# A change to a kernel

A Trainium2 kernel in raw Bass. Each change is traced through the code before it is run; then its result is given, and at the end why.

## The inputs

The reference program's inputs, by name, type and shape:

~~~text
L0_attn_hidden_states: float32 [4, 512, 128]
L0_attn_Wq: float32 [128, 128]
L0_attn_bq: float32 [128]
L0_attn_Wk: float32 [128, 128]
L0_attn_bk: float32 [128]
L0_attn_Wv: float32 [128, 128]
L0_attn_bv: float32 [128]
L0_attn_Wo: float32 [128, 128]
L0_attn_bo: float32 [128]
L0_attn_rel_emb: float32 [257, 8]
L0_attn_M: float32 [16, 8, 8]
L0_attn_z: float32 [16, 8]
L0_attn_gate_alpha: float32 []
L0_ffn_gate_w: float32 [128, 8]
L0_ffn_ew1: float32 [8, 128, 256]
L0_ffn_ew2: float32 [8, 128, 256]
L0_ffn_ew3: float32 [8, 256, 128]
L0_ffn_sw1: float32 [128, 256]
L0_ffn_sw2: float32 [128, 256]
L0_ffn_sw3: float32 [256, 128]
L1_attn_Wq_amp: float32 [128, 128]
L1_attn_Wk_amp: float32 [128, 128]
L1_attn_Wq_phi: float32 [128, 128]
L1_attn_Wk_phi: float32 [128, 128]
L1_attn_Wv: float32 [128, 128]
L1_attn_Wo: float32 [128, 128]
L1_attn_score_log_scale: float32 [16]
L1_ffn_gate_w: float32 [8, 128]
L1_ffn_w1: float32 [8, 128, 128]
L1_ffn_b1: float32 [8, 128]
L1_ffn_w2: float32 [8, 128, 128]
L1_ffn_b2: float32 [8, 128]
L1_ffn_w3: float32 [8, 128, 128]
L1_ffn_b3: float32 [8, 128]
L1_ffn_sw1: float32 [256, 128]
L1_ffn_sw2: float32 [256, 128]
L1_ffn_sw3: float32 [128, 256]
~~~

## The kernel

This version passes the check below. Parts that the changes do not touch are left out, as marked.

~~~python
from contextlib import ExitStack
from math import log, pi, sqrt
import numpy as np
import concourse.bass as bass
from concourse import mybir
F32 = mybir.dt.float32
BF16 = mybir.dt.bfloat16
ALU = mybir.AluOpType
ACT = mybir.ActivationFunctionType
AX = mybir.AxisListType
P = 128
B, S, D = 4, 512, 128
H, HD = 16, 8
T = S // P
E = 8
F0 = 256
HID = 128
REL = 128
NQ = 32
UQ = 64
NU = S // UQ
G2 = UQ // NQ
SLOTS = 6
ROWS = 2 * SLOTS * HD
Q_RUNS = ((0, 3), (3, 2), (5, 1))
K_RUNS = ((0, 3, 0), (3, 2, 1), (5, 1, 2))
RING = 14
TILE = H * UQ
NEG = -1e30
LN_EPS = 1e-5
X_GROUPS = (range(T - 1), range(T - 1, T))
B_H, B_U, B_O, B_PV, B_MISC, B_S = 0, 1, 2, 3, 4, 5
NSB = 3
AMP_BANK = (B_S + 2, B_MISC)
COLS_A = [("WqT", D), ("WkT", D), ("WvT", D), ("gate0", E), ("MZ", D + H), ("ident", P), ("idx", E),
# ... lines 36 to 38 left out
COLS_B = [("ew1", E * F0), ("ew2", E * F0), ("ew3", E * 2 * D)]
COLS_C = [("Wqa", D), ("Wka", D), ("Wqp", D), ("Wkp", D), ("Wv1", D), ("WoT1", D), ("gate1", E),
          ("tw1", E * HID), ("tw2", E * D), ("tw3", E * HID), ("tsw1", F0), ("tsw2", F0), ("tsw3", 2 * D)]
def ffn_banks(s):
    return (B_S + 2, B_MISC) if s < FFN_BEFORE and s % 2 else (B_H, B_U)
def offsets(cols):
    at, out = 0, {}
    for name, n in cols:
        out[name] = (at, n)
        at += n
    return out, at
OFF_A, NA = offsets(COLS_A)
OFF_B, NB = offsets(COLS_B)
OFF_C, NC = offsets(COLS_C)
SLOTS0 = NU * T
AT_MAX, AT_SUB, AT_EXP, AT_PV, AT_EVAC = 4, 7, 8, 9, 12
AT_NATURAL, AT_BACK, AT_OUT = 17, 18, 19
NSLOT0 = (NU - 2) * T + AT_OUT + 1
FFN_BEFORE = 10
ORDER1 = (1, 0)
PASS1_AT = {2: (3, 6, 8, 9), 3: (15, 18, 20, 21), 4: (28, 31, 33, 34)}
PASS2_AT = {6: (1, 3, 5), 7: (6, 8, 10)}
FFN_AT = {4: 10, 8: 11, 12: 12, 17: 13, 21: 14, 25: 15, 29: 16, 33: 17}
FFN_LAST = 33
AT_MIX = FFN_LAST + 5
def program(nc, x, wa, wb, wc, etab, out):
    ctx = ExitStack()
    with ctx:
        def sb(name, shape, dt=F32):
            return ctx.enter_context(nc.sbuf_tensor(name, shape, dt))
        def sem(name):
            s = ctx.enter_context(nc.semaphore(name))
            return s
        of_layer = ([], [])
        def sem0(name):
            s = sem(name)
            of_layer[0].append(s)
            return s
        def sem1(name):
            s = sem(name)
            of_layer[1].append(s)
            return s
        WA = sb("WA", [P, NA])
        WB = sb("WB", [P, NB])
        WC = sb("WC", [P, NC])
        def w(name, a=0, n=None):
            for off, t in ((OFF_A, WA), (OFF_B, WB), (OFF_C, WC)):
                if name in off:
                    at, width = off[name]
                    return t[:, at + a:at + a + (width if n is None else n)]
        ET = sb("ET", [P, 4 * P], BF16)
        QBD = sb("QBD", [P, H // 2, 2, S], BF16)
        KS = sb("KS", [P, 2, H // 2, S], BF16)
        QR = sb("QR", [P, H, S], BF16)
        KL = KS[:, :, :, :].rearrange("p a b s -> p (a b) s")
        QL = QR
        VP = sb("VP", [P, T, H, 32])
        RG = sb("RG", [P, RING * TILE])
        MB = sb("MB", [P, 2, TILE])
        X = sb("X", [P, T, D])
        XN = sb("XN", [P, T, D])
        XT = sb("XT", [P, S])
        G = sb("G", [P, T, D])
        TH = sb("TH", [P, S])
        AA = sb("AA", [P, S])
        HH = sb("HH", [P, 2, 2, S])
        ACC = sb("ACC", [P, T, D])
        SS = sb("SS", [P, T, D])
# ... lines 107 to 109 left out
        NM = sb("NM", [H * T, P])
        NR = sb("NR", [H * T, P])
        NMP = sb("NMP", [H * T, 3, P], BF16)
        CTX = sb("CTX", [P, 2, P])
        RDN = sb("RDN", [P, 4 * H])
        CN = sb("CN", [P, D])
        CT = sb("CT", [P, P])
        GBV = sb("GBV", [P, D])
        IDB = sb("IDB", [P, P], BF16)
        MKN = sb("MKN", [P, P], BF16)
        MKT = sb("MKT", [P, P], BF16)
# ... lines 121 to 129 left out
        WMK = sb("WMK", [P, T, 2 * E])
        WT = SS[0:2 * E, :, :].rearrange("p t d -> p (t d)")
        hb1 = sb("hb1", [P, E])
        def region(at, n, dt=F32):
            v = RG[:, at:at + n]
            return v if dt is F32 else v.bitcast(dt)
        F3 = region(0, 3 * S).rearrange("p (a s) -> p a s", a=3)
        R3 = region(3 * S, 3 * S).rearrange("p (a s) -> p a s", a=3)
        PARTS = region(6 * S, 9 * S // 2, BF16).rearrange("p (a c s) -> p a c s", a=3, c=3)
        QEO = region(11 * S, 3 * S, BF16).rearrange("p (a c s) -> p a c s", a=2, c=3)
        QMIN, QEX, SG, QMAX = (region((14 + i) * S, S) for i in range(4))
        NAB, EX, U1, C1, LNU, TP, ATP, SQ, RT = (region(2 * S * i, 2 * S).rearrange("p (t s) -> p t s", t=2) for i in range(9))
        SI, CO = (region((22 + 2 * i) * S, 2 * S).rearrange("p (t s) -> p t s", t=2) for i in range(2))
# ... lines 143 to 145 left out
        PCOL = (0, 512, 896, 1152)
        PH = 1280
        PL = region(0, 2 * 4 * PH).rearrange("p (b j n) -> p b j n", b=2, j=4)
        CT1 = region(20 * S, 2 * S).rearrange("p (a s) -> p a s", a=2)
        CN1 = region(22 * S, S).rearrange("p (t d) -> p t d", t=T)
        CTT = region(23 * S, S)
        XZ = region(24 * S, S).rearrange("p (t d) -> p t d", t=T)
        XS = region(26 * S, 2 * S).rearrange("p (a s) -> p a s", a=2)
        YT = G[:, :, :].rearrange("p t d -> p (t d)")
        C3 = (HH[:, 0, 0, :], ACC[:, :, :].rearrange("p t d -> p (t d)"))
        HE = HH[:, 0, 1, :]
        CC = HH[:, 1, :, :]
        MBE = MB[:, :, :].rearrange("p b (a s) -> p b a s", a=2)
        PS = ctx.enter_context(nc.psum_tensor("PS", [P, 8, 512], F32))
        def bank(i, n=512, a=0):
            return PS[:, i, a:a + n]
        d_q = nc.dram_tensor("d_q", [3, HD, H, S], BF16).ap()
        d_k = nc.dram_tensor("d_k", [2, SLOTS, HD, H, S], BF16).ap()
        d_e = nc.dram_tensor("d_e", [6, HD, H, S], BF16).ap()
        d_m = nc.dram_tensor("d_m", [2, H * G2, NQ], F32).ap()
        d_c = nc.dram_tensor("d_c", [2, 3, 2, HD, H, S], BF16).ap()
        d_n = nc.dram_tensor("d_n", [3, H * T, P], BF16).ap()
        d_w = nc.dram_tensor("d_w", [2 * E, S], F32).ap()
        d_t = nc.dram_tensor("d_t", [3, 2 * HD, 4 * P], BF16).ap()
# ... lines 170 to 197 left out
        ex_r, u_r, ln_r, amp_r, sq_r, msq_ps, rt_r, abs_r, cos_r, parts1, dc_out, l1_in = (
            sem1(n) for n in ("exp_abs", "one_plus", "ln", "amp", "amp_sq", "meansq_psum", "rms", "phase_abs",
                              "cos_sin", "parts1", "parts1_in_dram", "stacked1"))
        lge_r, lgx_r, wm_r, wt_ps, wt_r, dw_out, wb_in0, wb_in1, xs_r = (
            sem1(n) for n in ("l1_route_diff", "l1_route_exp", "weights1", "weights_psum", "weights_t", "weights_in_dram",
                              "expert_spread_even", "expert_spread_odd", "xs"))
        wb_in = (wb_in0, wb_in1)
        hu1_ps, th1_r, h1_r, fo1_ps, y_c, y_add, yt_ps, yn_r = (
            sem1(n) for n in ("hu1_psum", "tanh1", "hh1", "ffn1_psum", "expert_term", "y_added", "y_psum", "y_used"))
        s1_ps, s1_max, nmt_ps, nm_r, dn_out, nm_in = (
# ... lines 208 to 215 left out
        c1_r, lnsq_r, dc_q, he_r, c3_r, c3m_r, sig1_r, y1_r = (
            sem1(n) for n in ("softplus_rest", "ln_meansq", "q_parts1_in_dram", "hidden1", "gate1_rows", "gate1_masked", "sigmoid1", "silu1"))
        def from_layer0_to_1(eng, b):
            eng.sem_inc(s_l0_ended, 1)
            eng.wait_ge(s_l1_cleared, b + 1)
            eng.nop(nofuse=True)
        def end_sequence(eng, b):
            eng.sem_inc(s_ended, 1)
            eng.wait_ge(s_ended, (b + 1) * 5)
            eng.nop(nofuse=True)
        block = ctx.enter_context(nc.Block())
        @block.sync
        def _(sp):
# ... lines 229 to 243 left out
            with sp.Fori(0, B) as b:
# ... lines 245 to 286 left out
                for s in of_layer[0]:
                    sp.sem_clear(s)
                sp.wait_ge(wt_r, 1)
                sp.dma_start(d_w, WT[:, :]).then_inc(dw_out, 16)
                sp.wait_ge(dw_out, 16)
                def spread(e):
                    if e >= 2:
                        sp.wait_ge(c3m_r, e - 1)
                        sp.wait_ge(xs_r, e - 1)
                    for a in range(2):
                        sp.dma_start(MBE[:, e % 2, a, :], d_w[a * E + e:a * E + e + 1, :].to_broadcast([P, S])
                                     ).then_inc(wb_in[e % 2], 16)
                spread(0)
                spread(1)
                for n, t in enumerate(ORDER1):
# ... lines 302 to 305 left out
                for first, n, part in K_RUNS:
                    r = 2 * first * HD
                    sp.dma_start(KL[r:r + 2 * n * HD, :, :],
                                 d_c[1, part:part + 1].rearrange("c u d h s -> c (u d) (h s)")
                                 .to_broadcast([n, 2 * HD, H * S])).then_inc(l1_in, 16)
                sp.wait_ge(dc_q, 16)
                for first, n in Q_RUNS:
                    sp.dma_start(QL[2 * first * HD:2 * (first + n) * HD, :, :],
                                 d_c[0, 0:n].rearrange("c u d h s -> (c u d) h s")).then_inc(l1_in, 16)
                sp.dma_start(XN[:, :, :], x[bass.ds((b + 1) * S, S), :].rearrange("(t p) d -> p t d", p=P)).then_inc(x_next, 16)
                for e in range(2, 6):
                    spread(e)
                sp.wait_ge(nm_r, 1)
                sp.dma_start(d_n.rearrange("c r n -> r c n"), NMP[:, :, :]).then_inc(dn_out, 16)
                sp.wait_ge(dn_out, 16)
                sp.dma_start(QL[ROWS:ROWS + 3, :, :], d_n.rearrange("c (h t) n -> c h (t n)", h=H)).then_inc(nm_in, 16)
                spread(6)
                spread(7)
                sp.wait_ge(xo_r, 1)
                sp.dma_start(out[bass.ds(b * S, S), :].rearrange("(t p) d -> p t d", p=P), X[:, :, :]).then_inc(out_done, 16)
                end_sequence(sp, b)
            sp.wait_ge(out_done, 16 * (B + 1))
        @block.gpsimd
        def _(pool):
            nc.gpsimd.memset(QBD[:, :, :, :], 0.0).then_inc(s_pre_pool, 1)
            nc.gpsimd.memset(VP[:, :, :, :], 0.0).then_inc(s_pre_pool, 1)
            nc.gpsimd.memset(half[:, :], -0.5).then_inc(s_pre_pool, 1)
            pool.wait_ge(s_pre_pool, 3)
            v2 = VP[:, :, :, :].rearrange("p t (a two) c -> p (t a) two c", two=2)
            for two in range(2):
                nc.gpsimd.memset(v2[:, :, two, 16 + 8 * two:24 + 8 * two], 1.0).then_inc(s_pre_pool, 1)
            pool.wait_ge(s_pre_pool, 5)
            pool.wait_ge(first_norm, 1)
            nc.gpsimd.tensor_tensor(rs[:, :], ve[:, :], half[:, :], ALU.pow).then_inc(first_norm, 1)
            with pool.Fori(0, B) as b:
                nc.gpsimd.memset(QEO.rearrange("p a c s -> p (a c s)").bitcast(F32), 0.0).then_inc(qeo_zero, 1)
                pool.wait_ge(qeo_zero, 1)
                nc.gpsimd.memset(QR[ROWS:P, :, :].rearrange("p h s -> p (h s)").bitcast(F32), 0.0).then_inc(qr_zero, 1)
                pool.wait_ge(qr_zero, 1)
                pool.wait_ge(qk_sb, 2)
                nc.gpsimd.tensor_scalar(QMIN, F3[:, 0, :], 0.0, None, ALU.min).then_inc(qmin_ready, 1)
                nc.gpsimd.tensor_scalar(F3[:, 2, 0:S // 2], F3[:, 1, 0:S // 2], w("e_near"), None, ALU.add).then_inc(kf_ready, 1)
                nc.gpsimd.tensor_scalar(F3[:, 2, S // 2:S], F3[:, 1, S // 2:S], w("e_far"), None, ALU.add).then_inc(kf_ready, 1)
                pool.wait_ge(hi_ready, 3)
                nc.gpsimd.tensor_tensor(R3[:, 2, :], F3[:, 2, :], PARTS[:, 2, 0, :], ALU.subtract).then_inc(rest_ready, 1)
                pool.wait_ge(mid_ready, 2)
                nc.gpsimd.tensor_tensor(PARTS[:, 2, 2, :], R3[:, 2, :], PARTS[:, 2, 1, :], ALU.subtract).then_inc(kparts_ready, 1)
                nc.gpsimd.tensor_scalar(QMAX, F3[:, 0, :], 0.0, None, ALU.max).then_inc(qmax_ready, 1)
                pool.wait_ge(qexp_ready, 1)
                pool.wait_ge(qmax_ready, 1)
                nc.gpsimd.tensor_tensor(SG, QMAX, QEX, ALU.add).then_inc(sg_ready, 1)
                pool.wait_ge(gn_ready, 1)
                nc.gpsimd.tensor_tensor(G[:, :, :], G[:, :, :], GBV[:, None, :].to_broadcast([P, T, D]), ALU.add).then_inc(g_ready, 1)
                for u in range(NU):
                    pool.wait_ge(mb_in[u % 2], 16 * (u // 2 + 1))
                    for kb in range(1, T):
                        tile = region((T * u + kb) % RING * TILE, TILE)
                        pool.wait_ge(red_done, T * u + kb + 1)
                        nc.gpsimd.tensor_tensor(tile, tile, MB[:, u % 2, :], ALU.subtract).then_inc(sub_pool, 1)
                for n, tiles in enumerate(X_GROUPS):
                    a, z = tiles[0], tiles[-1] + 1
                    pool.wait_ge(var1, n + 1)
                    if n:
                        pool.wait_ge(rstd1, n)
                    nc.gpsimd.tensor_tensor(rs[:, a:z], ve[:, a:z], half[:, a:z], ALU.pow).then_inc(rstd1, 1)
                pool.wait_ge(xt1, 2)
                from_layer0_to_1(pool, b)
                def weighted(e):
                    pool.wait_ge(wb_in[e % 2], 32 * (e // 2 + 1))
                    if e >= 2:
                        pool.wait_ge(hu1_ps, 2 + e - 1)
                    nc.gpsimd.tensor_tensor(XS[:, e % 2, :], XT[:, :], MBE[:, e % 2, 0, :], ALU.mult).then_inc(xs_r, 1)
                def added(e):
                    pool.wait_ge(y_c, e + 1)
                    if e:
                        pool.wait_ge(y_add, e)
                    nc.gpsimd.tensor_tensor(YT[:, :], YT[:, :], CC[:, e % 2, :], ALU.add).then_inc(y_add, 1)
                def masked(e):
                    pool.wait_ge(c3_r, e + 1)
                    nc.gpsimd.tensor_tensor(C3[e % 2], C3[e % 2], MBE[:, e % 2, 1, :], ALU.mult).then_inc(c3m_r, 1)
                weighted(0)
                weighted(1)
                for e in range(E):
                    masked(e)
                    if e:
                        added(e - 1)
                    if e + 2 < E:
                        weighted(e + 2)
                added(E - 1)
                pool.wait_ge(var_next, 1)
                nc.gpsimd.tensor_tensor(rs[:, :], ve[:, :], half[:, :], ALU.pow).then_inc(rstd_next, 1)
                end_sequence(pool, b)
        @block.tensor
        def _(pe):
# ... lines 400 to 403 left out
            def transpose_tiles(done, src=XN, to=B_MISC):
                for t in range(T):
                    last = nc.tensor.transpose(bank(to, P, t * P), src[:, t, :], w("ident"))
                last.then_inc(done, 1)
            def transpose_group(n):
                pe.wait_ge(xn1, n + 1)
                for t in X_GROUPS[n]:
                    last = nc.tensor.transpose(bank(B_S + 2, P, t * P), XN[:, t, :], w("ident"))
                last.then_inc(xt_ps1, 1)
            def ffn_hidden(s):
                e, fi = s // 2, s % 2
                if s > FFN_BEFORE:
                    pe.wait_ge(hh_ready, s)
                elif s >= 2:
                    pe.wait_ge(hh_ready, s - 1)
                mm(bank(ffn_banks(s)[0]), w("sw1", fi * P, P) if e == 0 else w("ew1", (e - 1) * F0 + fi * P, P), XT[:, :],
                   start=True, stop=True)
            def ffn_gate(s):
                e, fi = s // 2, s % 2
                mm(bank(ffn_banks(s)[1]), w("sw2", fi * P, P) if e == 0 else w("ew2", (e - 1) * F0 + fi * P, P), XT[:, :],
                   start=True, stop=True).then_inc(hu_ps, 1)
# ... lines 425 to 437 left out
            def out_after(s):
                return s // 2 - 1 if s >= 2 and s % 2 == 0 else None
            def ffn_one(s):
                ffn_hidden(s)
                ffn_gate(s)
                if out_after(s) is not None:
                    ffn_out(out_after(s))
            def ffn_piece(i, second):
                if i in FFN_AT:
                    (ffn_gate if second else ffn_hidden)(FFN_AT[i])
                if i - 1 in FFN_AT and out_after(FFN_AT[i - 1]) is not None:
                    ffn_out(out_after(FFN_AT[i - 1]), range(2, T) if second else range(2))
                if i == FFN_LAST + 2 and second:
                    ffn_out(E)
# ... lines 452 to 475 left out
            def max_transpose(v):
                pe.wait_ge(m1_ready, v + 1)
                if v >= 4 and v % 2 == 0:
                    pe.wait_ge(ss_ready, (v - 4) // 2 + 1)
                elif v:
                    pe.wait_ge(m2_ready, v)
                nc.tensor.transpose(PS[0:H * G2, B_MISC, 0:P], M1[:, 0:H * G2], w("ident")).then_inc(mt_ps, 1)
# ... lines 483 to 497 left out
            def natural(c):
                pe.wait_ge(ctx_ready, 2 * c + 2)
                if c < T - 1:
                    pe.wait_ge(m2_ready, 2 * c + 4)
                else:
                    pe.wait_ge(ss_ready, c)
                for a in range(2):
                    last = nc.tensor.transpose(bank(B_MISC, P, a * P), CTX[:, a, :], w("ident"))
                last.then_inc(nat_ps, 1)
            def back(c):
                pe.wait_ge(cn_ready, c + 1)
                nc.tensor.transpose(bank(B_MISC, P), CN[:, :], w("ident")).then_inc(back_ps, 1)
            def attn_out(c):
                pe.wait_ge(ct_ready, c + 1)
                mm(bank(B_MISC, P), CT[:, :], w("WoT"), start=True, stop=True).then_inc(at_ps, 1)
            def ffn1_shared(s):
                pe.wait_ge(s_wc, 16)
                if s:
                    pe.wait_ge(h1_r, s)
                mm(bank(B_H), w("tsw1", s * P, P), XT[:, :], start=True, stop=True)
                mm(bank(B_U), w("tsw2", s * P, P), XT[:, :], start=True, stop=True).then_inc(hu1_ps, 1)
            def ffn1_shared_out():
                pe.wait_ge(h1_r, 2)
                pe.wait_ge(v_set1, 1)
                mm(bank(B_O), w("tsw3", 0, D), HH[:, 0, 0, :], start=True, stop=False)
                mm(bank(B_O), w("tsw3", D, D), HH[:, 0, 1, :], start=False, stop=True).then_inc(fo1_ps, 1)
            def expert1_in(e):
                pe.wait_ge(xs_r, e + 1)
                pe.wait_ge(he_r, e) if e else pe.wait_ge(h1_r, 2)
                if e:
                    pe.wait_ge(c3_r, e)
                mm(bank(B_H), w("tw1", e * HID, HID), XS[:, e % 2, :], start=True, stop=True)
                mm(bank(B_U), w("tw3", e * HID, HID), XS[:, e % 2, :], start=True, stop=True).then_inc(hu1_ps, 1)
            def expert1_out(e):
                pe.wait_ge(he_r, e + 1)
                pe.wait_ge(y_c, e) if e else pe.wait_ge(yn_r, 1)
                mm(bank(B_O), w("tw2", e * D, D), HE, start=True, stop=True).then_inc(fo1_ps, 1)
            def s1_bank(n, tile, heads):
                if n >= NSB:
                    pe.wait_ge(s1_max, n - NSB + 1)
                width = (tile + 1) * P
                ps = bank(B_S + n % NSB)
                for a, h in enumerate(heads):
                    o = ps[:, a * width:(a + 1) * width]
                    mm(o, QL[:, h, tile * P:(tile + 1) * P], KL[:, h, 0:width], start=a == 0, stop=False,
                       skip_group_check=True)
                    last = mm(o[:, tile * P:width], IDB[:, :], MKN[:, :], start=False, stop=True, skip_group_check=True)
                last.then_inc(s1_ps, 1)
# ... lines 546 to 576 left out
            with pe.Fori(0, B) as b:
# ... lines 578 to 625 left out
                for n, t in enumerate(ORDER1):
                    mm(bank(B_S + n), w(("Wqp", "Wkp")[t]), XT[:, :], start=True, stop=True).then_inc(phi_ps, 1)
                for n, t in enumerate(ORDER1):
                    mm(bank(AMP_BANK[t]), w(("Wqa", "Wka")[t]), XT[:, :], start=True, stop=True).then_inc(amp_ps, 1)
                for t in range(T):
                    last = mm(bank(B_PV, E, t * E), XT[:, t * P:(t + 1) * P], w("gate1"), start=True, stop=True)
# ... lines 632 to 637 left out
                for n, t in enumerate(ORDER1):
                    pe.wait_ge(tp_sb, n + 1)
                    pe.wait_ge(sq_r, n + 1)
                    mm(bank(B_S + n), w("mean8"), SQ[:, t, :], start=True, stop=True).then_inc(msq_ps, 1)
                pe.wait_ge(wm_r, 1)
                for t in range(T):
                    last = nc.tensor.transpose(PS[0:2 * E, B_PV, t * P:(t + 1) * P], WMK[:, t, :], w("ident"))
                last.then_inc(wt_ps, 1)
                ffn1_shared_out()
                for e in range(2):
                    expert1_in(e)
                    expert1_out(e)
                pe.wait_ge(lnsq_r, 2)
                pe.wait_ge(amp_r, 2)
                pe.wait_ge(l1_in, 16 * 6)
                n = 0
                for tile in range(T):
                    per = (4, 2, 1, 1)[tile]
# ... lines 656 to 662 left out
                                expert1_out(e)
                pe.wait_ge(s1_max, n)
                nc.tensor.transpose(PS[0:H * T, B_MISC, 0:P], M1[:, :], w("ident")).then_inc(nmt_ps, 1)
                expert1_in(5)
                expert1_out(5)
                pe.wait_ge(nm_in, 16)
                for gq in range(4):
                    half_, two = gq // 2, gq % 2
# ... lines 671 to 704 left out
        def _(act):
            A = nc.scalar.activation
            act.wait_ge(s_wa, 16)
            A(gate_e, w("alpha"), ACT.Exp, scale=-1.0).then_inc(s_gexp, 1)
            def ffn_tanh(s):
                act.wait_ge(hu_ps, s + 1)
                if s:
                    act.wait_ge(hh_ready, s)
                A(TH[:, :], bank(ffn_banks(s)[0]), ACT.Tanh, scale=0.5).then_inc(th_ready, 1)
            def exp_tile(v, kb):
                if kb == 0:
                    act.wait_ge(sub_dve, v + 1)
                else:
                    act.wait_ge(sub_pool, 3 * v + kb)
                tile = region((4 * v + kb) % RING * TILE, TILE)
                A(tile, tile, ACT.Exp, scale=1.0 / sqrt(HD)).then_inc(p_ready, 1)
            with act.Fori(0, B) as b:
# ... lines 722 to 774 left out
                for n, t in enumerate(ORDER1):
                    act.wait_ge(phi_ps, n + 1)
                    A(TP[:, t, :], bank(B_S + n), ACT.Tanh).then_inc(tp_sb, 1)
                for n, t in enumerate(ORDER1):
                    act.wait_ge(amp_ps, n + 1)
                    A(NAB[:, t, :], bank(AMP_BANK[t]), ACT.Abs).then_inc(abz_r, 1)
                for n, t in enumerate(ORDER1):
                    act.wait_ge(abz_r, n + 1)
                    A(EX[:, t, :], NAB[:, t, :], ACT.Exp, scale=-1.0).then_inc(ex_r, 1)
                act.wait_ge(tp_sb, 2)
                A(ATP, TP, ACT.Abs).then_inc(abs_r, 1)
                act.wait_ge(lge_r, 1)
                A(EQ[:, :, :], KEY[:, :, :], ACT.Exp).then_inc(lgx_r, 1)
                def tanh1(s):
                    act.wait_ge(hu1_ps, s + 1)
                    if s:
                        act.wait_ge(h1_r, s)
                    A(TH[:, :], bank(B_H), ACT.Tanh, scale=0.5).then_inc(th1_r, 1)
                def expert_act(e):
                    act.wait_ge(hu1_ps, 3 + e)
                    if e == 0:
                        act.wait_ge(h1_r, 2)
                    else:
                        act.wait_ge(sig1_r, e)
                    A(TH[:, :], bank(B_H), ACT.Tanh, scale=0.5, bias=hb1[:, e:e + 1]).then_inc(th1_r, 1)
                    if e >= 2:
                        act.wait_ge(y_c, e - 1)
                    elif e == 0:
                        act.wait_ge(fo1_ps, 1)
                    A(C3[e % 2], bank(B_U), ACT.Identity, bias=w("b3", e, 1)).then_inc(c3_r, 1)
                    act.wait_ge(th1_r, 3 + e)
                    if e:
                        act.wait_ge(he_r, e)
                    A(AA[:, :], TH[:, :], ACT.Identity, scale=0.5, bias=halfc).then_inc(sig1_r, 1)
                tanh1(0)
                act.wait_ge(abs_r, 1)
                A(SI, TP, ACT.Sin, scale=pi).then_inc(cos_r, 1)
                A(CO, ATP, ACT.Sin, scale=-pi, bias=w("halfpi")).then_inc(cos_r, 1)
                for n, t in enumerate(ORDER1):
                    act.wait_ge(u_r, n + 1)
# ... lines 815 to 818 left out
                for n, t in enumerate(ORDER1):
                    act.wait_ge(msq_ps, n + 1)
                    A(RT[:, t, :], bank(B_S + n), ACT.Ln, bias=epsc).then_inc(lnsq_r, 1)
                for n, t in enumerate(ORDER1):
                    act.wait_ge(lnsq_r, n + 1)
                    A(RT[:, t, :], RT[:, t, :], ACT.Exp, scale=-0.5, **({} if t else {"bias": qbias})).then_inc(rt_r, 1)
                tanh1(1)
                for n, t in enumerate(ORDER1):
                    act.wait_ge(cs_r, n + 1)
                    A(PARTS1[:, t, 0, :, :], CS4[:, t, :, :], ACT.Copy).then_inc(hi1_r, 1)
                for n, t in enumerate(ORDER1):
                    act.wait_ge(rest1_r, n + 1)
                    A(PARTS1[:, t, 1, :, :], R4[:, t, :, :], ACT.Copy).then_inc(mid1_r, 1)
                for e in range(6):
                    expert_act(e)
                def exp1(n):
                    for c, (at, width) in enumerate(((0, 512), (512, 384), (896, 384))):
                        act.wait_ge(s2_ps, 3 * n + c + 1)
                        if n >= 8 and c == 0:
                            act.wait_ge(pv1, n // 4 - 1)
                        A(PL[:, n // 4 % 2, n % 4, at:at + width], bank(B_S + c, width), ACT.Exp).then_inc(p1_r, 1)
                for gq in range(4):
                    for j in range(4):
# ... lines 842 to 850 left out
                act.wait_ge(yt_ps, 1)
                act.wait_ge(he_r, E)
                A(TH[:, :], bank(B_O), ACT.Tanh, scale=0.5).then_inc(ga1, 1)
                end_sequence(act, b)
        @block.vector
        def _(dve):
            V = nc.vector
            steps = [0]
            def link(ins):
                steps[0] += 1
                ins.then_inc(chain_dve, 1)
                dve.wait_ge(chain_dve, steps[0])
# ... lines 863 to 873 left out
            V.tensor_scalar(hb1[:, :], w("b1"), 0.5, None, ALU.mult)
# ... lines 875 to 889 left out
            def norm_stats(done, src=X):
                for t in range(T):
                    last = V.bn_stats(st[:, t, :], src[:, t, :])
                link(last)
                for t in range(T):
                    last = V.bn_aggr(mv[:, t, :], st[:, t, :])
                link(last)
                V.tensor_scalar(ve[:, :], mv[:, :, 1], LN_EPS, None, ALU.add).then_inc(done, 1)
            def norm_apply(rstd, done, src=X, to=XN):
                dve.wait_ge(rstd, 1)
                for t in range(T):
                    last = V.tensor_scalar(to[:, t, :], src[:, t, :], mv[:, t, 0:1], rs[:, t:t + 1], ALU.subtract, ALU.mult)
                last.then_inc(done, 1)
            def set_v(ready, done):
                dve.wait_ge(ready, 1)
                v = bank(B_O).rearrange("p (a two d) -> p a two d", two=2, d=HD)
                o = VP[:, :, :, :].rearrange("p t (a two) c -> p (t a) two c", two=2)
                for two in range(2):
                    last = V.tensor_copy(o[:, :, two, 8 * two:8 * two + 8], v[:, :, two, :])
                last.then_inc(done, 1)
            def over(v):
                return v[:, :, None].to_broadcast([P, T, E])
            idx = w("idx")[:, None, :].to_broadcast([P, T, E])
            def first_max(a, m, oh):
                link(V.tensor_reduce(m, a, AX.X, ALU.max))
                link(V.tensor_tensor(KEY[:, :, :], a, over(m), ALU.is_equal))
                link(V.tensor_tensor(KEY[:, :, :], KEY[:, :, :], idx, ALU.mult))
                link(V.tensor_reduce(km[:, :], KEY[:, :, :], AX.X, ALU.max))
                link(V.tensor_tensor(oh, KEY[:, :, :], over(km), ALU.is_equal))
            def without(a, oh):
                link(V.scalar_tensor_tensor(out=a, in0=oh, scalar=-3e38, in1=a, op0=ALU.mult, op1=ALU.add))
            def split(full, rest, parts):
                link(V.tensor_copy(parts[0], full))
                link(V.tensor_tensor(rest, full, parts[0], ALU.subtract))
                link(V.tensor_copy(parts[1], rest))
                return V.tensor_tensor(parts[2], rest, parts[1], ALU.subtract)
            def ffn_hh(s):
                e, fi = s // 2, s % 2
                dve.wait_ge(th_ready, s + 1)
                link(V.scalar_tensor_tensor(out=AA[:, :], in0=TH[:, :], scalar=1.0, in1=bank(ffn_banks(s)[0]), op0=ALU.add, op1=ALU.mult))
                if e >= 2:
                    dve.wait_ge(fo_ps, e - 1)
                V.tensor_tensor(HH[:, e % 2, fi, :], AA[:, :], bank(ffn_banks(s)[1]), ALU.mult).then_inc(hh_ready, 1)
                dve.wait_ge(hh_ready, s + 1)
            def ffn_acc(e):
                dve.wait_ge(fo_ps, e + 1)
                if e == 0:
                    link(V.tensor_scalar(ACC[:, :, :].rearrange("p t d -> p (t d)"), bank(B_O), 0.5, None, ALU.mult))
                else:
                    for t in range(T):
                        last = V.scalar_tensor_tensor(out=ACC[:, t, :], in0=bank(B_O, P, t * P), scalar=W8[:, t, e - 1:e],
                                                      in1=ACC[:, t, :], op0=ALU.mult, op1=ALU.add)
                    link(last)
                V.engine_nop().then_inc(fo_used, 1)
            def ffn_dve(s):
                ffn_hh(s)
                if s >= 2 and s % 2 == 0:
                    ffn_acc(s // 2 - 1)
# ... lines 948 to 962 left out
            def norm_group(n):
                dve.wait_ge(rstd1, n + 1)
                for t in X_GROUPS[n]:
                    last = V.tensor_scalar(XN[:, t, :], X[:, t, :], mv[:, t, 0:1], rs[:, t:t + 1], ALU.subtract, ALU.mult)
                last.then_inc(xn1, 1)
            def xt_group(n):
                dve.wait_ge(xt_ps1, n + 1)
                a, z = X_GROUPS[n][0] * P, (X_GROUPS[n][-1] + 1) * P
                V.tensor_copy(XT[:, a:z], PS[:, B_S + 2, a:z]).then_inc(xt1, 1)
# ... lines 972 to 980 left out
            with dve.Fori(0, B) as b:
# ... lines 982 to 1101 left out
                def shared_hh(s):
                    dve.wait_ge(th1_r, s + 1)
                    link(V.scalar_tensor_tensor(out=AA[:, :], in0=TH[:, :], scalar=1.0, in1=bank(B_H), op0=ALU.add, op1=ALU.mult))
                    link(V.tensor_scalar(AA[:, :], AA[:, :], 0.5, None, ALU.mult))
                    V.tensor_tensor(HH[:, 0, s, :], AA[:, :], bank(B_U), ALU.mult).then_inc(h1_r, 1)
                    dve.wait_ge(h1_r, s + 1)
# ... lines 1108 to 1123 left out
                link(V.tensor_tensor(WMK[:, :, E:2 * E], OH1[:, :, :], OH2[:, :, :], ALU.add))
                V.tensor_tensor(WMK[:, :, 0:E], WM[:, :, :], WMK[:, :, E:2 * E], ALU.mult).then_inc(wm_r, 1)
                dve.wait_ge(cos_r, 2)
                dve.wait_ge(amp_r, 2)
# ... lines 1128 to 1131 left out
                for n, t in enumerate(ORDER1):
                    dve.wait_ge(rt_r, n + 1)
                    V.tensor_tensor(CS4[:, t, :, :], CS4[:, t, :, :], RT[:, t, None, :].to_broadcast([P, 2, S]), ALU.mult
                                    ).then_inc(cs_r, 1)
                dve.wait_ge(wt_ps, 1)
                V.tensor_copy(WT[:, :], PS[0:2 * E, B_PV, :]).then_inc(wt_r, 1)
                for n, t in enumerate(ORDER1):
                    dve.wait_ge(hi1_r, n + 1)
# ... lines 1140 to 1148 left out
                def expert_h(e):
                    dve.wait_ge(sig1_r, e + 1)
                    dve.wait_ge(fo1_ps, e + 1)
                    V.scalar_tensor_tensor(out=HE, in0=bank(B_H), scalar=w("b1", e, 1), in1=AA[:, :],
                                           op0=ALU.add, op1=ALU.mult).then_inc(he_r, 1)
                def expert_y(e):
                    dve.wait_ge(fo1_ps, e + 2)
                    dve.wait_ge(c3m_r, e + 1)
                    if e >= 2:
                        dve.wait_ge(y_add, e - 1)
                    V.scalar_tensor_tensor(out=CC[:, e % 2, :], in0=bank(B_O), scalar=w("b2", e, 1), in1=C3[e % 2],
                                           op0=ALU.add, op1=ALU.mult).then_inc(y_c, 1)
                for e in range(2):
                    expert_h(e)
                    expert_y(e)
                n = 0
                for tile in range(T):
                    per = (4, 2, 1, 1)[tile]
# ... lines 1167 to 1178 left out
                dve.wait_ge(nmt_ps, 1)
                link(V.tensor_scalar(NM[:, :], PS[0:H * T, B_MISC, 0:P], -1.0, None, ALU.mult))
                split(NM[:, :], NR[:, :], [NMP[:, c, :] for c in range(3)]).then_inc(nm_r, 1)
                for e in range(5, E):
                    expert_h(e)
                    expert_y(e)
                dve.wait_ge(x_next, 16)
                norm_stats(var_next, XN)
                norm_apply(rstd_next, xn_next, XN, XZ)
                dve.wait_ge(xs_r, E)
                dve.wait_ge(xt_next_ps, 1)
                V.tensor_copy(XT[:, :], bank(B_U)).then_inc(xt_next, 1)
                rd1 = RDN[:, 0:2 * H].rearrange("p (a two) -> p a two", two=2)
                for a in range(2):
# ... lines 1193 to 1198 left out
                dve.wait_ge(back1_ps, 1)
                V.tensor_copy(CTT, bank(B_U)).then_inc(ctt_r, 1)
                dve.wait_ge(ga1, 1)
                V.scalar_tensor_tensor(out=AA[:, :], in0=TH[:, :], scalar=1.0, in1=bank(B_O), op0=ALU.add, op1=ALU.mult
# ... lines 1203 to 1206 left out
                xf = X[:, :, :].rearrange("p t d -> p (t d)")
                V.scalar_tensor_tensor(out=xf, in0=AA[:, :], scalar=0.5, in1=xf, op0=ALU.mult, op1=ALU.add).then_inc(xo_r, 1)
                dve.wait_ge(xo_r, 1)
                end_sequence(dve, b)
                dve.sem_clear(chain_dve)
def kernel(**inputs):
# ... lines 1213 to 1215 left out
    def col(v):
        return np.asarray(v).reshape(P, 1)
    by_dim = np.arange(D).reshape(H, HD).T.ravel()
    def a0(n):
        return g["L0_attn_" + n]
    def f0(n):
        return g["L0_ffn_" + n]
    def a1(n):
        return g["L1_attn_" + n]
    def f1(n):
        return g["L1_ffn_" + n]
# ... lines 1227 to 1235 left out
    def rows(v):
        return np.broadcast_to(v[None, :], (P, v.shape[0]))
    def two(v):
        return v.reshape(2, P, -1).transpose(1, 0, 2).reshape(P, -1)
    rel = a0("rel_emb")
    parts = {
# ... lines 1242 to 1245 left out
        "alpha": np.broadcast_to(a0("gate_alpha").reshape(1, 1), (P, 1)), "sls": col(np.tile(a1("score_log_scale"), HD)),
# ... lines 1247 to 1259 left out
    def pack(cols):
        return np.ascontiguousarray(np.concatenate([parts[n].reshape(P, k) for n, k in cols], 1, dtype=np.float32))
# ... lines 1262 to 1270 left out
    args = [nc.dram_tensor(n, a.shape, mybir.dt.from_np(a.dtype), kind="ExternalInput").ap() for n, a in arrays.items()]
    args.append(nc.dram_tensor("out", (B * S, D), F32, kind="ExternalOutput").ap())
# ... lines 1273 to 1276 left out
~~~

## The check

Each version is built for the chip and then run in the instruction-level simulator with its race detector on. The run must end, and the outputs must be finite and agree with the reference within bounds. A version can fail by a data race, a semaphore race, a deadlock, NaN or inf, wrong values, a read of memory that it has not written, or a refusal by the build. The simulator fills memory that was never written with NaN and refuses most reads of bytes that still belong to an earlier tile. The race detector takes semaphore waits and drains, with what follows from them, as order. Queue order serves between TensorE's matmuls and transposes, except in the row-tile case below; on another engine it does not order a compute instruction's write after an earlier compute instruction's read, whatever the distance. It also counts as data races, when nothing orders them, two engines on one PSUM bank and 32-partition quadrant, reads included; two matmuls from different row tiles of one tiling mode into one bank and quadrant; and two Pool instructions in which different Q7 cores both read or both write the same 16 partitions, the cores being counted from each operand's start partition. A wait on an engine's compute instruction covers its earlier compute instructions. Most reads of SBUF or PSUM bytes last written under another tensor's name are refused, padding included.

## Change 1, to the kernel above

~~~diff
--- before.py
+++ after.py
@@ -41,6 +41,8 @@
           ("tw1", E * HID), ("tw2", E * D), ("tw3", E * HID), ("tsw1", F0), ("tsw2", F0), ("tsw3", 2 * D)]
 def ffn_banks(s):
     return (B_S + 2, B_MISC) if s < FFN_BEFORE and s % 2 else (B_H, B_U)
+def expert_banks(e):
+    return (B_S, B_S + 1) if e < WINDOW and e % 2 else (B_H, B_U)
 def offsets(cols):
     at, out = 0, {}
     for name, n in cols:
@@ -56,8 +58,10 @@
 NSLOT0 = (NU - 2) * T + AT_OUT + 1
 FFN_BEFORE = 10
 ORDER1 = (1, 0)
-PASS1_AT = {2: (3, 6, 8, 9), 3: (15, 18, 20, 21), 4: (28, 31, 33, 34)}
-PASS2_AT = {6: (1, 3, 5), 7: (6, 8, 10)}
+PASS1_AT = {4: (3, 7, 10, 12), 5: (20, 24, 27, 29)}
+MID = 6
+PASS2_AT = {7: (1, 3, 5)}
+WINDOW = 4
 FFN_AT = {4: 10, 8: 11, 12: 12, 17: 13, 21: 14, 25: 15, 29: 16, 33: 17}
 FFN_LAST = 33
 AT_MIX = FFN_LAST + 5
@@ -155,7 +159,10 @@
         C3 = (HH[:, 0, 0, :], ACC[:, :, :].rearrange("p t d -> p (t d)"))
         HE = HH[:, 0, 1, :]
         CC = HH[:, 1, :, :]
-        MBE = MB[:, :, :].rearrange("p b (a s) -> p b a s", a=2)
+        def spread_of(e):
+            if 2 <= e < 6:
+                return region((6 + 2 * e) * S, 2 * S).rearrange("p (a s) -> p a s", a=2)
+            return MB[:, e % 2, :].rearrange("p (a s) -> p a s", a=2)
         PS = ctx.enter_context(nc.psum_tensor("PS", [P, 8, 512], F32))
         def bank(i, n=512, a=0):
             return PS[:, i, a:a + n]
@@ -198,10 +205,10 @@
         ex_r, u_r, ln_r, amp_r, sq_r, msq_ps, rt_r, abs_r, cos_r, parts1, dc_out, l1_in = (
             sem1(n) for n in ("exp_abs", "one_plus", "ln", "amp", "amp_sq", "meansq_psum", "rms", "phase_abs",
                               "cos_sin", "parts1", "parts1_in_dram", "stacked1"))
-        lge_r, lgx_r, wm_r, wt_ps, wt_r, dw_out, wb_in0, wb_in1, xs_r = (
+        lge_r, lgx_r, wm_r, wt_ps, wt_r, dw_out, wb_in0, wb_in1, wb_in2, wb_in3, xs_r = (
             sem1(n) for n in ("l1_route_diff", "l1_route_exp", "weights1", "weights_psum", "weights_t", "weights_in_dram",
-                              "expert_spread_even", "expert_spread_odd", "xs"))
-        wb_in = (wb_in0, wb_in1)
+                              "expert_spread0", "expert_spread1", "expert_spread2", "expert_spread3", "xs"))
+        wb_in = (wb_in0, wb_in1, wb_in2, wb_in3)
         hu1_ps, th1_r, h1_r, fo1_ps, y_c, y_add, yt_ps, yn_r = (
             sem1(n) for n in ("hu1_psum", "tanh1", "hh1", "ffn1_psum", "expert_term", "y_added", "y_psum", "y_used"))
         s1_ps, s1_max, nmt_ps, nm_r, dn_out, nm_in = (
@@ -290,12 +297,14 @@
                 sp.dma_start(d_w, WT[:, :]).then_inc(dw_out, 16)
                 sp.wait_ge(dw_out, 16)
                 def spread(e):
-                    if e >= 2:
-                        sp.wait_ge(c3m_r, e - 1)
-                        sp.wait_ge(xs_r, e - 1)
+                    if e >= 4:
+                        sp.wait_ge(xs_r, e - 3)
+                    if e >= 6:
+                        sp.wait_ge(c3m_r, e - 5)
+                        sp.wait_ge(xs_r, e - 5)
                     for a in range(2):
-                        sp.dma_start(MBE[:, e % 2, a, :], d_w[a * E + e:a * E + e + 1, :].to_broadcast([P, S])
-                                     ).then_inc(wb_in[e % 2], 16)
+                        sp.dma_start(spread_of(e)[:, a, :], d_w[a * E + e:a * E + e + 1, :].to_broadcast([P, S])
+                                     ).then_inc(wb_in[e % 4], 16)
                 spread(0)
                 spread(1)
                 for n, t in enumerate(ORDER1):
@@ -308,19 +317,19 @@
                     sp.dma_start(KL[r:r + 2 * n * HD, :, :],
                                  d_c[1, part:part + 1].rearrange("c u d h s -> c (u d) (h s)")
                                  .to_broadcast([n, 2 * HD, H * S])).then_inc(l1_in, 16)
+                spread(2)
+                spread(3)
                 sp.wait_ge(dc_q, 16)
                 for first, n in Q_RUNS:
                     sp.dma_start(QL[2 * first * HD:2 * (first + n) * HD, :, :],
                                  d_c[0, 0:n].rearrange("c u d h s -> (c u d) h s")).then_inc(l1_in, 16)
                 sp.dma_start(XN[:, :, :], x[bass.ds((b + 1) * S, S), :].rearrange("(t p) d -> p t d", p=P)).then_inc(x_next, 16)
-                for e in range(2, 6):
+                for e in range(4, E):
                     spread(e)
                 sp.wait_ge(nm_r, 1)
                 sp.dma_start(d_n.rearrange("c r n -> r c n"), NMP[:, :, :]).then_inc(dn_out, 16)
                 sp.wait_ge(dn_out, 16)
                 sp.dma_start(QL[ROWS:ROWS + 3, :, :], d_n.rearrange("c (h t) n -> c h (t n)", h=H)).then_inc(nm_in, 16)
-                spread(6)
-                spread(7)
                 sp.wait_ge(xo_r, 1)
                 sp.dma_start(out[bass.ds(b * S, S), :].rearrange("(t p) d -> p t d", p=P), X[:, :, :]).then_inc(out_done, 16)
                 end_sequence(sp, b)
@@ -371,10 +380,10 @@
                 pool.wait_ge(xt1, 2)
                 from_layer0_to_1(pool, b)
                 def weighted(e):
-                    pool.wait_ge(wb_in[e % 2], 32 * (e // 2 + 1))
+                    pool.wait_ge(wb_in[e % 4], 32 * (e // 4 + 1))
                     if e >= 2:
                         pool.wait_ge(hu1_ps, 2 + e - 1)
-                    nc.gpsimd.tensor_tensor(XS[:, e % 2, :], XT[:, :], MBE[:, e % 2, 0, :], ALU.mult).then_inc(xs_r, 1)
+                    nc.gpsimd.tensor_tensor(XS[:, e % 2, :], XT[:, :], spread_of(e)[:, 0, :], ALU.mult).then_inc(xs_r, 1)
                 def added(e):
                     pool.wait_ge(y_c, e + 1)
                     if e:
@@ -382,15 +391,15 @@
                     nc.gpsimd.tensor_tensor(YT[:, :], YT[:, :], CC[:, e % 2, :], ALU.add).then_inc(y_add, 1)
                 def masked(e):
                     pool.wait_ge(c3_r, e + 1)
-                    nc.gpsimd.tensor_tensor(C3[e % 2], C3[e % 2], MBE[:, e % 2, 1, :], ALU.mult).then_inc(c3m_r, 1)
+                    nc.gpsimd.tensor_tensor(C3[e % 2], C3[e % 2], spread_of(e)[:, 1, :], ALU.mult).then_inc(c3m_r, 1)
                 weighted(0)
                 weighted(1)
                 for e in range(E):
+                    if e + 2 < E:
+                        weighted(e + 2)
                     masked(e)
                     if e:
                         added(e - 1)
-                    if e + 2 < E:
-                        weighted(e + 2)
                 added(E - 1)
                 pool.wait_ge(var_next, 1)
                 nc.gpsimd.tensor_tensor(rs[:, :], ve[:, :], half[:, :], ALU.pow).then_inc(rstd_next, 1)
@@ -523,11 +532,15 @@
                 mm(bank(B_O), w("tsw3", D, D), HH[:, 0, 1, :], start=False, stop=True).then_inc(fo1_ps, 1)
             def expert1_in(e):
                 pe.wait_ge(xs_r, e + 1)
-                pe.wait_ge(he_r, e) if e else pe.wait_ge(h1_r, 2)
-                if e:
-                    pe.wait_ge(c3_r, e)
-                mm(bank(B_H), w("tw1", e * HID, HID), XS[:, e % 2, :], start=True, stop=True)
-                mm(bank(B_U), w("tw3", e * HID, HID), XS[:, e % 2, :], start=True, stop=True).then_inc(hu1_ps, 1)
+                if e == 0:
+                    pe.wait_ge(h1_r, 2)
+                elif e == 1:
+                    pe.wait_ge(lnsq_r, 2)
+                else:
+                    pe.wait_ge(he_r, e - 1 if e <= WINDOW else e)
+                    pe.wait_ge(c3_r, e - 1 if e <= WINDOW else e)
+                mm(bank(expert_banks(e)[0]), w("tw1", e * HID, HID), XS[:, e % 2, :], start=True, stop=True)
+                mm(bank(expert_banks(e)[1]), w("tw3", e * HID, HID), XS[:, e % 2, :], start=True, stop=True).then_inc(hu1_ps, 1)
             def expert1_out(e):
                 pe.wait_ge(he_r, e + 1)
                 pe.wait_ge(y_c, e) if e else pe.wait_ge(yn_r, 1)
@@ -644,11 +657,14 @@
                     last = nc.tensor.transpose(PS[0:2 * E, B_PV, t * P:(t + 1) * P], WMK[:, t, :], w("ident"))
                 last.then_inc(wt_ps, 1)
                 ffn1_shared_out()
-                for e in range(2):
+                expert1_in(0)
+                for e in range(1, WINDOW):
                     expert1_in(e)
-                    expert1_out(e)
+                    expert1_out(e - 1)
+                expert1_out(WINDOW - 1)
                 pe.wait_ge(lnsq_r, 2)
                 pe.wait_ge(amp_r, 2)
+                pe.wait_ge(c3_r, WINDOW)
                 pe.wait_ge(l1_in, 16 * 6)
                 n = 0
                 for tile in range(T):
@@ -663,8 +679,8 @@
                                 expert1_out(e)
                 pe.wait_ge(s1_max, n)
                 nc.tensor.transpose(PS[0:H * T, B_MISC, 0:P], M1[:, :], w("ident")).then_inc(nmt_ps, 1)
-                expert1_in(5)
-                expert1_out(5)
+                expert1_in(MID)
+                expert1_out(MID)
                 pe.wait_ge(nm_in, 16)
                 for gq in range(4):
                     half_, two = gq // 2, gq % 2
@@ -796,12 +812,12 @@
                         act.wait_ge(h1_r, 2)
                     else:
                         act.wait_ge(sig1_r, e)
-                    A(TH[:, :], bank(B_H), ACT.Tanh, scale=0.5, bias=hb1[:, e:e + 1]).then_inc(th1_r, 1)
+                    A(TH[:, :], bank(expert_banks(e)[0]), ACT.Tanh, scale=0.5, bias=hb1[:, e:e + 1]).then_inc(th1_r, 1)
                     if e >= 2:
                         act.wait_ge(y_c, e - 1)
                     elif e == 0:
                         act.wait_ge(fo1_ps, 1)
-                    A(C3[e % 2], bank(B_U), ACT.Identity, bias=w("b3", e, 1)).then_inc(c3_r, 1)
+                    A(C3[e % 2], bank(expert_banks(e)[1]), ACT.Identity, bias=w("b3", e, 1)).then_inc(c3_r, 1)
                     act.wait_ge(th1_r, 3 + e)
                     if e:
                         act.wait_ge(he_r, e)
@@ -829,7 +845,7 @@
                 for n, t in enumerate(ORDER1):
                     act.wait_ge(rest1_r, n + 1)
                     A(PARTS1[:, t, 1, :, :], R4[:, t, :, :], ACT.Copy).then_inc(mid1_r, 1)
-                for e in range(6):
+                for e in range(MID + 1):
                     expert_act(e)
                 def exp1(n):
                     for c, (at, width) in enumerate(((0, 512), (512, 384), (896, 384))):
@@ -1149,7 +1165,7 @@
                 def expert_h(e):
                     dve.wait_ge(sig1_r, e + 1)
                     dve.wait_ge(fo1_ps, e + 1)
-                    V.scalar_tensor_tensor(out=HE, in0=bank(B_H), scalar=w("b1", e, 1), in1=AA[:, :],
+                    V.scalar_tensor_tensor(out=HE, in0=bank(expert_banks(e)[0]), scalar=w("b1", e, 1), in1=AA[:, :],
                                            op0=ALU.add, op1=ALU.mult).then_inc(he_r, 1)
                 def expert_y(e):
                     dve.wait_ge(fo1_ps, e + 2)
@@ -1158,9 +1174,11 @@
                         dve.wait_ge(y_add, e - 1)
                     V.scalar_tensor_tensor(out=CC[:, e % 2, :], in0=bank(B_O), scalar=w("b2", e, 1), in1=C3[e % 2],
                                            op0=ALU.add, op1=ALU.mult).then_inc(y_c, 1)
-                for e in range(2):
+                expert_h(0)
+                for e in range(1, WINDOW):
                     expert_h(e)
-                    expert_y(e)
+                    expert_y(e - 1)
+                expert_y(WINDOW - 1)
                 n = 0
                 for tile in range(T):
                     per = (4, 2, 1, 1)[tile]
@@ -1179,7 +1197,7 @@
                 dve.wait_ge(nmt_ps, 1)
                 link(V.tensor_scalar(NM[:, :], PS[0:H * T, B_MISC, 0:P], -1.0, None, ALU.mult))
                 split(NM[:, :], NR[:, :], [NMP[:, c, :] for c in range(3)]).then_inc(nm_r, 1)
-                for e in range(5, E):
+                for e in range(MID, E):
                     expert_h(e)
                     expert_y(e)
                 dve.wait_ge(x_next, 16)
~~~

### Trace

1. Hunks in order.
- `expert_banks(e)` is new: odd e below WINDOW use (B_S, B_S+1), banks 5 and 6; all others use (B_H, B_U), banks 0 and 1.
- Schedule: pass 1 now holds experts 4 and 5, `MID = 6`, pass 2 holds 7, `WINDOW = 4`.
- `spread_of(e)`: e=2..5 move into RG at (6+2e)*S; 0, 1, 6, 7 stay in MB.
- `wb_in` grows to four semaphores.
- SP `spread`: new waits, indexed e%4; spread(2) and (3) issue after the K loads, 4..7 after the Q loads and the x load.
- Pool: `weighted(e + 2)` moves ahead of `masked(e)`.
- PE: `expert1_in` gets new waits and banks; in/out are staggered for experts 0..3; a `c3_r` wait is added; MID replaces 5.
- ACT: banks, and `range(MID + 1)`.
- DVE: banks, staggered h/y, `range(MID, E)`.

2. RG addresses. S=512 and RG is 14*1024 = 28S. spread_of(2)=10S..12S, (3)=12S..14S, (4)=14S..16S, (5)=16S..18S. These are the bytes of TP, ATP, SQ and RT, and later of PL (2*4*1280 = 20S, half b=1 at 10S..20S). Everything is under RG's own name. XS at 26S, CT1 at 20S and XZ at 24S are untouched. The definitions of PARTS1, R4 and CS4 are left out (lines 143 to 145), so no overlap can be read there.

3. Are the old readers of 10S..18S finished when the DMAs write? TP and ATP are read by `A(SI, TP, ACT.Sin...)` and `A(CO, ATP, ...)`. DVE runs `dve.wait_ge(cos_r, 2)` before its rotation and split work. SQ is read by the `mean8` matmuls, whose result passes through `lnsq_r`, `rt_r` and `cs_r`. RT is last read by the CS4 multiply, which DVE does for both t before `hi1_r`. SP issues spread(2) after the K loads, which read d_c; the name `parts1_in_dram` and those loads require finished K parts, hence DVE past all of the above. The exact SP waits (302 to 305) are left out. spread(4) and (5) come after `sp.wait_ge(dc_q, 16)` as well. The visible tenants are dead.

4. Does PL overwrite a spread still in use? `exp1(n)` with n=4..7 writes 10S..20S. The latest reader is `masked(5)`, at 17S..18S, which is inside n=6 and 7. PE's `expert1_out(6)` does `pe.wait_ge(y_c, e)`, that is y_c>=6, so expert_y(5) is done, and that had `dve.wait_ge(c3m_r, e + 1)` = 6, so masked(5) is done. PE then waits `nm_in` and only afterwards issues the pass-2 scores; ACT's `act.wait_ge(s2_ps, ...)` carries the order on. Earlier readers masked(2..4) and weighted(2..5) precede on Pool, covered by the same count. That chain holds.

5. Semaphore wb_in. Slot 0 serves e=0 and 4; two DMAs of 16 each give 32, then 64. weighted(e) waits 32*(e//4+1). Can spread(4) add to wb_in0 before weighted(0)'s wait? spread(4) waits xs_r>=1, so weighted(0) has completed. spread(5): xs_r 2. spread(6): xs_r 3, with c3m_r 1 freeing MB slot 0 from expert 0. spread(7): xs_r 4, c3m_r 2 for MB slot 1. The numbers agree. The new names come from `sem1`, so they join the layer-1 list; the line clearing that list is left out.

6. PSUM occupancy.
- Expert 1 writes B_S and B_S+1, last holding the mean-square sums read by `A(RT..., bank(B_S + n), ACT.Ln...)`; `lnsq_r, 2` covers both.
- Expert 2 on B_H/B_U replaces expert 0: he_r 1, c3_r 1.
- Expert 3 replaces 1: he_r 2, c3_r 2.
- Expert 4 replaces 2: he_r 3, c3_r 3.
- Expert 5 replaces 4: he_r 5, c3_r 5. Expert 6 replaces 5: 6 and 6.

The Tanh read precedes the sigmoid and so he_r. Does the first score into B_S collide with expert 3's readers? `expert1_out(3)` waits he_r 4, and the new `pe.wait_ge(c3_r, WINDOW)` covers the read of B_S+1. The PSUM skill page asks for guarding by bank and quadrant; each pair here is guarded.

7. Single buffers. HE: expert_h(e) waits fo1_ps e+1, meaning out(e-1) has finished reading. B_O: out(e) waits y_c e. AA: ACT waits he_r e before rewriting. TH: sig1_r e. C3[e%2]: y_c e-1 before expert e's write. CC[e%2]: y_add e-1. XS[e%2]: weighted(e) waits hu1_ps e+1, which counts two shared plus experts 0..e-2. All survive the new stagger since each wait is by count and each of these semaphores is raised by one engine's compute instructions, still in expert order.

8. Deadlock, first trips. PE: in0, in1, out0, in2, out1, in3, out2, out3. DVE: h0, h1, y0, h2, y1, h3, y2, y3. Pool: w0, w1, w2, m0, w3, m1, a0, w4, m2, a1, w5, m3, a2, w6, m4...
- h0 gives he_r 1; out0 gives fo1_ps 2; act(1) has hu1_ps 4 from in1; h1 proceeds.
- y0 needs c3m_r 1: m0 follows w2, which needs wb_in2=32 and hu1_ps 3. spread(2) waits on nothing from the experts.
- in2 needs xs_r 3, he_r 1, c3_r 1: met. act(2) needs y_c 1 for C3[0]: y0 has no need of act(2). out1 needs he_r 2 and y_c 1: met.
- h2 needs fo1_ps 3 from out1; y1 needs m1, behind w3 (hu1_ps 4): met.
- in3 needs he_r 2, c3_r 2, xs_r 4. act(3) needs y_c 2. h3 needs out2 (he_r 3, y_c 2): met.
- y2 needs m2, behind w4: hu1_ps 5 from in2, and wb_in0=64 from spread(4), behind dc_q and xs_r 1 (w0) on SP.
- y3 needs m3, behind w5: hu1_ps 6 (in3), wb_in1=64; out3 needs y_c 3.

No cycle there.

9. Middle and last. w6 needs hu1_ps 7, from in4 in pass 1, so m4 lags in4; y4 needs m4. Could the moved weighted block something earlier? m3, which y3 needs, stands before w6. With 4-tuples (3,7,10,12) and (20,24,27,29) the order is increasing, as in the previous tuples, so a later step of PE or DVE waits only for an earlier one, if the tuple means in, h, out, y; the loops (656 to 662, 1167 to 1178) and score_tile are left out. w7 needs hu1_ps 8 from in5, then m5 and y5. Expert 6: in6 has xs_r 7, he_r 6, c3_r 6; act(6) waits y_c 5; DVE reaches h6 after `nm_r`. SP's spreads 6 and 7 need only xs_r 4 and c3m_r 2, before SP's `nm_r` wait, so SP does not stall. Expert 7 takes the pass-2 places 1, 3, 5 formerly held by 6; each expert 0..7 appears once on every printed engine.

10. Correction to step 3: since spread(2) and (3) now start before the `dc_q` wait, they could overlap the Q parts' processing if PARTS1 or R4 lay at 10S..14S. The sizes leave room elsewhere (0..10S and 18S..22S hold R4, PARTS1 and CS4 exactly), but the lines are unseen and nothing is concluded.

11. Legality. Pool operands remain SBUF fp32, starting at partition 0; VectorE's `scalar_tensor_tensor` has one PSUM input; DMA destinations are SBUF rows. No space is added.

12. Weighing: no fault appears in printed lines. The riskiest new access is the DMA into RG at 10S..18S against PL, closed by y_c 6 in `expert1_out(6)`; against the left-out tenants it rests on unseen lines. The forecast is a pass, with a data race the likeliest alternative.

Verdict before the run: it passes the check (chance of passing: 83 in 100).

### Result

The version passed the check.

## Why change 1 passed

A near version failed with a semaphore race:

~~~text
SemaphoreRace: Pool (I-462) waits for semaphore $204 expert_spread_even >= 64, which can be met by SP (I-309) (incremented it to 48), SP (I-310) (incremented it to 64) and also by SP (I-324) (incremented it to 80), SP (I-325) (incremented it to 96): on hardware the wait may pass after either.
~~~

From that version to this one:

~~~diff
--- before.py
+++ after.py
@@ -206,8 +206,8 @@
             sem1(n) for n in ("exp_abs", "one_plus", "ln", "amp", "amp_sq", "meansq_psum", "rms", "phase_abs",
                               "cos_sin", "parts1", "parts1_in_dram", "stacked1"))
-        lge_r, lgx_r, wm_r, wt_ps, wt_r, dw_out, wb_in0, wb_in1, xs_r = (
+        lge_r, lgx_r, wm_r, wt_ps, wt_r, dw_out, wb_in0, wb_in1, wb_in2, wb_in3, xs_r = (
             sem1(n) for n in ("l1_route_diff", "l1_route_exp", "weights1", "weights_psum", "weights_t", "weights_in_dram",
-                              "expert_spread_even", "expert_spread_odd", "xs"))
-        wb_in = (wb_in0, wb_in1)
+                              "expert_spread0", "expert_spread1", "expert_spread2", "expert_spread3", "xs"))
+        wb_in = (wb_in0, wb_in1, wb_in2, wb_in3)
         hu1_ps, th1_r, h1_r, fo1_ps, y_c, y_add, yt_ps, yn_r = (
             sem1(n) for n in ("hu1_psum", "tanh1", "hh1", "ffn1_psum", "expert_term", "y_added", "y_psum", "y_used"))
@@ -298,4 +298,6 @@
                 sp.wait_ge(dw_out, 16)
                 def spread(e):
+                    if e >= 4:
+                        sp.wait_ge(xs_r, e - 3)
                     if e >= 6:
                         sp.wait_ge(c3m_r, e - 5)
@@ -303,5 +305,5 @@
                     for a in range(2):
                         sp.dma_start(spread_of(e)[:, a, :], d_w[a * E + e:a * E + e + 1, :].to_broadcast([P, S])
-                                     ).then_inc(wb_in[e % 2], 16)
+                                     ).then_inc(wb_in[e % 4], 16)
                 spread(0)
                 spread(1)
@@ -379,5 +381,5 @@
                 from_layer0_to_1(pool, b)
                 def weighted(e):
-                    pool.wait_ge(wb_in[e % 2], 32 * (e // 2 + 1))
+                    pool.wait_ge(wb_in[e % 4], 32 * (e // 4 + 1))
                     if e >= 2:
                         pool.wait_ge(hu1_ps, 2 + e - 1)
~~~

The place most easily broken is the count on the expert-spread semaphores. Four spreads can now be in flight before Pool uses them. With two semaphores, Pool waits in `weighted(2)` for `wb_in[0]` at 32*(2//2+1) = 64. Spreads 0 and 2 supply it with 2*32 = 64. Nothing printed in the near version makes SP hold spread(4) until that wait has passed or until the increments of spreads 0 and 2 have arrived, so its two DMAs can raise the same semaphore to 80 and 96.

The message names this: `expert_spread_even >= 64`, met by I-309 and I-310 (48, 64) and also by I-324 and I-325 (80, 96). That the two pairs are spreads 2 and 4 is likely, by their counts. The DMA page gives the hazard: with two DMAs in flight on one semaphore, a later one's early engine completions can fill the count before the earlier has landed.

In this version `wb_in[e % 4]` gives experts 0 to 3 a semaphore each. A second use comes only after `sp.wait_ge(xs_r, e - 3)`: spread(4) needs xs_r 1, so `weighted(0)` has passed its wait for 32. The same holds for 5, 6 and 7 with xs_r 2, 3 and 4. The old kernel was protected by `sp.wait_ge(xs_r, e - 1)` before each reuse.

On a chip. No chip run of this version is shown, and a pass in the simulator leaves that open.

The trace in hindsight. The forecast was right. Step 5 decided it: it asked whether spread(4) can add before the wait in weighted(0), and closed it with xs_r>=1; its values for 5, 6 and 7 recount correctly. Steps 7 and 9 are false. Step 7: "TH: sig1_r e"; for e == 0 the printed wait is `act.wait_ge(h1_r, 2)`. Step 7 also says "out(e) waits y_c e", but out(0) waits `yn_r`, 1. Its other formulas have the same gap at the first experts: `he_r` for AA is waited for only from e = 1, and `y_c` for C3, `y_add` for CC and `hu1_ps` for XS only from e = 2. Step 9: "only xs_r 4 and c3m_r 2, before SP's `nm_r` wait, so SP does not stall"; spread(7)'s code waits xs_r 4, then c3m_r 2 and xs_r 2, so SP can stall there, though no cycle follows. Steps 3, 9 and 10 rested on left-out lines; the pass settles their overlap and order doubts for the simulator only.

To carry over. When a change lets more DMAs run ahead of their consumer, check for each semaphore that every later DMA's increment is ordered after the wait on the earlier count, or after the increments which that wait counts.
